# A change to a kernel

A Trainium2 kernel in raw Bass. Each change is traced through the code before it is run; then its result is given, and at the end why.

## The inputs

The reference program's inputs, by name, type and shape:

~~~text
L0_attn_x: float32 [4, 512, 128]
L0_attn_conv1_w: float32 [512, 1, 5]
L0_attn_conv1_b: float32 [512]
L0_attn_conv2_w: float32 [128, 4, 5]
L0_attn_conv2_b: float32 [128]
L0_attn_ln0_g: float32 [128]
L0_attn_ln0_b: float32 [128]
L0_attn_Wq: float32 [4, 128, 128]
L0_attn_bq: float32 [4, 128]
L0_attn_Wk: float32 [4, 128, 128]
L0_attn_bk: float32 [4, 128]
L0_attn_Wv: float32 [4, 128, 128]
L0_attn_bv: float32 [4, 128]
L0_attn_lnA_g: float32 [4, 128]
L0_attn_lnA_b: float32 [4, 128]
L0_attn_W1: float32 [128, 512]
L0_attn_b1: float32 [512]
L0_attn_W2: float32 [512, 128]
L0_attn_b2: float32 [128]
L0_attn_ln2_g: float32 [128]
L0_attn_ln2_b: float32 [128]
L0_ffn_keys: float32 [16, 128]
L0_ffn_w1: float32 [16, 512, 128]
L0_ffn_b1: float32 [16, 512]
L0_ffn_w2: float32 [16, 128, 512]
L0_ffn_b2: float32 [16, 128]
L0_ffn_rw: float32 [16, 128]
L0_ffn_rb: float32 [16]
L0_c: float32 [4, 128]
L0_wmod: float32 [128, 768]
L1_attn_Wq: float32 [128, 32]
L1_attn_Wk: float32 [128, 32]
L1_attn_Wvdown: float32 [128, 32]
L1_attn_Wvup: float32 [32, 128]
L1_ffn_Wqkv: float32 [6, 128, 3072]
L1_ffn_q_scale: float32 [6, 64]
L1_ffn_k_scale: float32 [6, 64]
L1_ffn_Wo: float32 [6, 1024, 128]
L1_ffn_ln_g: float32 [6, 128]
L1_ffn_ln_b: float32 [6, 128]
L1_ffn_W1: float32 [6, 128, 682]
L1_ffn_b1: float32 [6, 682]
L1_ffn_W2: float32 [6, 341, 128]
L1_ffn_b2: float32 [6, 128]
L1_c: float32 [4, 128]
L1_wmod: float32 [128, 768]
~~~

## The kernel

This version passes the check below. Parts that the changes do not touch are left out, as marked.

~~~python
from contextlib import ExitStack
import numpy as np
import concourse.bass as bass
from concourse import mybir
F32 = mybir.dt.float32
BF16 = mybir.dt.bfloat16
I32 = mybir.dt.int32
ALU = mybir.AluOpType
ACT = mybir.ActivationFunctionType
AX_X = mybir.AxisListType.X
ds = bass.ds
D = 128
NB, N = 4, 512
T = NB * N
# ... lines 15 to 23 left out
    def wait(self, mark):
        self.eng.wait_ge(self.sem, self.base + mark)
# ... lines 26 to 32 left out
def rsqrt(dve, ch, y, x, half, tmp, first, op, consts=None):
# ... lines 34 to 68 left out
def norm_tokens(c, dve, ch, out, src, stats, mv, rs, eps, consts=None):
# ... lines 70 to 75 left out
        last = dve.tensor_scalar(out[:, t, :], src[:, t, :], mv[:, t, 0:1], rs[:, 0, t:t + 1],
                                 ALU.subtract, ALU.mult)
# ... lines 78 to 85 left out
    def sb(self, name, shape, dt=F32, keep=False):
        return (self.stack if keep else self.stage).enter_context(self.nc.sbuf_tensor(name, shape, dt))
# ... lines 88 to 97 left out
def wait(eng, sem, value):
    if not isinstance(value, int) or value > 0:
        eng.wait_ge(sem, value)
def shape_constants():
# ... lines 102 to 120 left out
    half = np.arange(0, 64, 2, dtype=np.float32)
# ... lines 122 to 126 left out
    for kind, f in (("q", 8 * scale), ("k", (1.0 / scale).astype(np.float32))):
# ... lines 128 to 150 left out
    both = c.sb("tables_layer", [128, max(width["L0"], width["L1"])], keep=True)
# ... lines 152 to 173 left out
    c.ident_bf = c.sb("ident_bf", [D, D], BF16, keep=True)
    c.band_bf = c.sb("band_bf", [D, 2, 256], BF16, keep=True)
# ... lines 176 to 226 left out
def adaln(c, layer, part, loads=None, yn=None):
    nc, n = c.nc, f"n{layer}{part}_"
    NT = NB * TILES
# ... lines 230 to 233 left out
    rs = c.sb(n + "rs", [128, 3, NT])
# ... lines 235 to 241 left out
    with nc.Block() as block:
# ... lines 243 to 262 left out
        def _(act):
            act.wait_ge(s_rs, call + 1)
            for b in range(2):
                for t in range(TILES):
                    k = b * TILES + t
                    last = act.activation(yn[:, k, :], psX[b][:, 128 * t:128 * t + 128], ACT.Identity,
                                          bias=shift[:, k:k + 1], scale=rs[:, 0, k:k + 1])
# ... lines 270 to 297 left out
def convolutions(c, loads):
    nc = c.nc
    O, K, G, CG = 4, 5, 4, 32
# ... lines 301 to 319 left out
    rs = c.sb("c_rs", [128, 3, TILES])
# ... lines 321 to 327 left out
    with nc.Block() as block:
# ... lines 329 to 341 left out
        def _(act):
            act.wait_ge(s["z"], 1)
            def padded(b):
                wait(act, s["c1"], (b - 1) * G)
                act.activation(hp[b % 2][:, 2:2 + N], c.H[:, b * N:(b + 1) * N], ACT.Copy).then_inc(s["hp"], 1)
# ... lines 347 to 353 left out
            for b in range(NB):
                wait(act, s["c2"], b - 1)
                for g in range(G):
                    act.wait_ge(s["c1"], b * G + g + 1)
                    act.activation(hid[b % 2][:, g, 2:2 + N], psC[g][:, :], ACT.Gelu, bias=cols[:, g:g + 1]).then_inc(s["hid"], 1)
# ... lines 359 to 364 left out
        def _(pe):
            def conv1(b):
                pe.wait_ge(s["hp"], b + 1)
                wait(pe, s["hid"], b * G)
                for k in range(K):
                    for g in range(G):
                        rows = slice(CG * g, CG * g + CG)
# ... lines 372 to 434 left out
def feed_forward(c, w):
# ... lines 436 to 444 left out
    rs = [c.sb(f"f_rs{j}", [128, 4, TILES]) for j in range(2)]
# ... lines 446 to 450 left out
    s = {k: c.sem("f_s_" + k) for k in ("z", "c1", "hh", "o", "y", "tr", "rs", "yn", "back", "ya", "x")}
    s_ch = c.sem("f_s_dve")
    bb = lambda b: slice(b * N, (b + 1) * N)
    with nc.Block() as block:
# ... lines 455 to 495 left out
        def _(act):
            def hidden(b, j):
                wait(act, s["o"], b - 1)
                act.wait_ge(s["c1"], b * C + j + 1)
                act.activation(hh[b % 2][:, j, :], psC[j][:, :], ACT.Gelu, bias=cols[:, j:j + 1]).then_inc(s["hh"], 1)
            def normalised(b):
                act.wait_ge(s["rs"], b + 1)
                wait(act, s["back"], b - 1)
                for t in range(TILES):
                    last = act.activation(yn[b % 2][:, t, :], psN[b % 2][:, 128 * t:128 * t + 128], ACT.Identity,
                                          bias=rs[b % 2][:, 3, t:t + 1], scale=rs[b % 2][:, 0, t:t + 1])
# ... lines 507 to 525 left out
        def _(dve):
# ... lines 527 to 534 left out
            def scales(b):
# ... lines 536 to 546 left out
                dve.scalar_tensor_tensor(out=rs[u][:, 3, :], in0=mv[u][:, :, 0], scalar=-1.0, in1=rs[u][:, 0, :],
                                         op0=ALU.mult, op1=ALU.mult).then_inc(s["rs"], 1)
# ... lines 549 to 558 left out
def linear_attention(c):
    nc = c.nc
    LAYERS, NH, HD = 4, 16, 8
    UN = 2
    wqkv = [c.sb(f"la_wqkv{layer}", [D, 3 * D]) for layer in range(LAYERS)]
    lcols = c.sb("la_cols", [D, 3, LAYERS])
    bias = c.sb("la_bias", [D, 4 * D])
# ... lines 566 to 568 left out
    def loads(sp):
        for layer in range(LAYERS):
            sp.dma_start(wqkv[layer][:, :], c.ins["w_qkv0"][layer]).then_inc(s_w[layer], 16)
            sp.dma_start(bias[32 * layer:32 * layer + 32, :], c.ins["b_kv0"][layer].to_broadcast([32, 4 * D])).then_inc(s_c, 16)
# ... lines 573 to 577 left out
    with ExitStack() as inner:
# ... lines 579 to 595 left out
        rs = [c.sb(f"la_rs{u}", [128, 4, TILES]) for u in range(UN)]
# ... lines 597 to 608 left out
        s_bias, s_ku, s_n, s_r = (c.sem("la_s_chain_" + k) for k in ("bias", "ku", "norm", "rsqrt"))
# ... lines 610 to 630 left out
        with nc.Block() as block:
# ... lines 632 to 635 left out
            def _(pe):
                def step(kind, b, g, layer):
# ... lines 638 to 643 left out
                    elif kind == "kv":
# ... lines 645 to 647 left out
                        rows = slice(32 * layer, 32 * layer + 32)
                        if g == 0:
                            pe.wait_ge(s["b3"], 1)
                        for j in range(2):
                            pe.matmul(psK[u][:, j, :], ones[rows, :], bias3[rows, :], start=True, stop=False,
                                      skip_group_check=True)
# ... lines 654 to 706 left out
            def _(act):
                def step(kind, b, g, layer):
                    u = b % UN
                    halves_of = lambda k: psK[u][:, :, :].rearrange("p j (t k c) -> p (j t) k c", t=2, k=2)[:, :, k, :]
                    if kind == "qg":
                        act.wait_ge(s["q"], g + 1)
                        act.activation(psQ[u][:, :], psQ[u][:, :], ACT.Gelu, bias=lcols[:, 0, layer:layer + 1]).then_inc(s["qg"], 1)
                    elif kind == "qp":
                        wait(act, s["d"], g - 1)
                        act.wait_ge(s["qg"], g + 1)
                        act.activation(qp[u][:, :], psQ[u][:, :], ACT.Identity, bias=c21[:, 0:1]).then_inc(s["qp"], 1)
# ... lines 718 to 723 left out
                    elif kind == "v":
                        wait(act, s["a"], g - 1)
                        act.wait_ge(s["kv"], g + 1)
                        act.activation(vv[u][:, :, :], halves_of(1), ACT.Copy).then_inc(s["v"], 1)
                    elif kind == "k1":
                        wait(act, s["o"], g - 1)
                        act.wait_ge(s["r"], g + 1)
                        act.activation(kvm[u][:, 1, :], psA[:, D:2 * D], ACT.Copy).then_inc(s["k1"], 1)
                    elif kind == "zd":
# ... lines 733 to 735 left out
                        act.activation(z[u][:, 0, :], den, ACT.Identity, bias=c21[:, 1:2]).then_inc(s["zd"], 1)
                    elif kind == "na":
                        wait(act, s["t"], g - 1)
                        act.wait_ge(s["rs"], g + 1)
# ... lines 740 to 743 left out
                    else:
                        act.wait_ge(s["t"], g + 1)
                        act.activation(c.H[:, b * N:(b + 1) * N], psT[:, :], ACT.Identity,
                                       bias=lcols[:, 2, layer:layer + 1], scale=lcols[:, 1, layer:layer + 1]).then_inc(s["h"], 1)
# ... lines 748 to 751 left out
            def _(dve):
                def step(kind, b, g, layer):
# ... lines 754 to 798 left out
                    elif kind == "nb":
                        ch = Chain(dve, s_n, 4, g)
                        dve.wait_ge(s["yr"], g + 1)
                        wait(dve, s["rs"], g - 1)
# ... lines 803 to 821 left out
            def _(pool):
                def step(kind, b, g, layer):
# ... lines 824 to 838 left out
                    else:
# ... lines 840 to 844 left out
                        pool.tensor_tensor(rs[u][:, 3, :], rs[u][:, 1, :], rs[u][:, 0, :], ALU.mult).then_inc(s["rs"], 1)
# ... lines 846 to 852 left out
def experts(c):
    nc = c.nc
    E, TOPK, C, NT = 16, 4, 4, T // 128
# ... lines 856 to 888 left out
    rows = nc.dram_tensor("gate_rows", (E, 1, T), F32).ap()
# ... lines 890 to 897 left out
    def loads(sp):
# ... lines 899 to 902 left out
        sp.dma_start(c.tables_1, c.ins["tables_1_in"]).then_inc(s["tab"], 16)
# ... lines 904 to 909 left out
    with nc.Block() as block:
        @block.sync
        def _(sp):
            sp.wait_ge(s["gT"], 1)
            for b in range(NB):
                sp.dma_start(rows[:, 0, at(b)], gT[32 * b:32 * b + E, :]).then_inc(s["rows"], 16)
            sp.wait_ge(s["rows"], 16 * NB)
            for e in range(E):
# ... lines 918 to 921 left out
                sp.dma_start(gb[e % 2][:, :], rows[e].to_broadcast([128, T])).then_inc(s[f"gb{e % 2}"], 16)
            sp.wait_ge(s["tab"], 16)
        @block.tensor
        def _(pe):
# ... lines 926 to 949 left out
            def logits():
# ... lines 951 to 953 left out
                for b in range(NB):
                    pe.matmul(psY[2][32 * b:32 * b + 32, :], kr[:, b, :], c.H[:, at(b)], start=True, stop=False,
                              skip_group_check=True)
                pe.wait_ge(s["hsq"], NB)
                for b in range(NB):
                    last = pe.matmul(psY[2][32 * b:32 * b + 32, :], nones[:, :], hsq[:, at(b)], start=False, stop=True,
                                     skip_group_check=True)
# ... lines 961 to 986 left out
        def _(act):
            def split_hidden(b):
                act.activation(Hhi[:, at(b)], c.H[:, at(b)], ACT.Copy).then_inc(s["hhi"], 1)
            def split_weights(e):
                act.wait_ge(s[f"we{e % 2}"], (e // 2 + 1) * 32)
                wait(act, s["y"], (e - 1) * NB)
                act.activation(whi[e % 2][:, :, :], raw[e % 2][:, :, :], ACT.Copy).then_inc(s["whi"], 1)
            def gelu(n, j):
# ... lines 995 to 997 left out
                act.activation(hh[b % 2][:, j, :], psH[j][:, :], ACT.Gelu, bias=b1(e, j)).then_inc(s["hh"], 1)
            def round_hidden(n, j):
# ... lines 1000 to 1002 left out
                act.activation(ghi[b % 2][:, j, :], hh[b % 2][:, j, :], ACT.Copy).then_inc(s["ghi"], 1)
# ... lines 1004 to 1007 left out
            for n in range(UNITS):
# ... lines 1009 to 1018 left out
                if n == 1:
                    act.wait_ge(s["lg"], 1)
                    act.activation(gate[:, :, :], lg[:, :, :], ACT.Exp).then_inc(s["exp"], 1)
# ... lines 1022 to 1135 left out
def causal_attention(c):
    nc = c.nc
    DQ = 32
# ... lines 1139 to 1160 left out
    mx = [c.sb(f"a_mx{u}", [128, 2]) for u in range(2)]
    sm = [c.sb(f"a_sm{u}", [128, 2]) for u in range(2)]
    psS = [c.ps(f"a_psS{p}", (128, 2, 512)) for p in range(2)]
    psT = c.ps("a_psT", (128, 2, 512))
    psO = c.ps("a_psO", (128, 2, 512))
    s = {k: c.sem("a_s_" + k) for k in ("fill", "wv", "wve", "q", "qe", "k", "ke", "v", "ve", "s", "left", "diag", "mx", "e", "pr",
                                        "t", "te", "o", "x")}
    s_ch = c.sem("a_s_dve")
    with nc.Block() as block:
# ... lines 1170 to 1175 left out
        def _(pe):
# ... lines 1177 to 1182 left out
            def scores(u):
# ... lines 1184 to 1186 left out
                for j in range(2):
                    rows = slice(DQ * (2 * p + j), DQ * (2 * p + j) + DQ)
# ... lines 1189 to 1191 left out
            def by_keys(u):
                pe.wait_ge(s["pr"], u + 1)
                wait(pe, s["te"], u)
                for j in range(2):
                    for kk in range(TILES):
                        cols = slice(128 * kk, 128 * kk + 128)
                        last = pe.transpose(psT[:, j, cols], pr[u % 2][:, j, cols], c.ident[:, :])
                last.then_inc(s["t"], 1)
            def attend(u):
                t, p = UNITS[u]
                pe.wait_ge(s["te"], u + 1)
# ... lines 1203 to 1209 left out
            pe.matmul(psS[1][:, 1, 0:D], wvd[:, :], wvu[:, :], start=True, stop=True).then_inc(s["wv"], 1)
            for j, done in enumerate(("q", "k")):
                for b in range(NB):
                    last = pe.matmul(psS[0][DQ * b:DQ * b + DQ, j, :], wqk[:, j, :], c.H[:, b * N:(b + 1) * N], start=True,
                                     stop=True, skip_group_check=True)
# ... lines 1215 to 1234 left out
        def _(act):
            def left(u):
                t, p = UNITS[u]
                if t:
                    act.wait_ge(s["s"], u + 1)
                    act.activation(sc[u][:, :, 0:128 * t], psS[p][:, :, 0:128 * t], ACT.Copy, scale=DQ ** -0.5).then_inc(s["left"], 1)
            def exponentials(u):
                act.wait_ge(s["mx"], u + 1)
# ... lines 1243 to 1245 left out
                for j in range(2):
                    last = act.activation(pr[u % 2][:, j, :], sc[u][:, j, :], ACT.Exp, bias=mx[u % 2][:, j:j + 1],
                                          accum_out=sm[u % 2][:, j:j + 1])
                last.then_inc(s["e"], 1)
            def evacuate(u):
                act.wait_ge(s["t"], u + 1)
                wait(act, s["o"], u - 1)
                act.activation(pT[u % 2][:, :, :, :], psT[:, :, :].rearrange("p j (t c) -> p j t c", t=TILES),
                               ACT.Copy).then_inc(s["te"], 1)
            act.wait_ge(s["wv"], 1)
            act.activation(wv[:, :], psS[1][:, 1, 0:D], ACT.Copy).then_inc(s["wve"], 1)
            act.wait_ge(s["q"], 1)
            act.activation(q[:, :], psS[0][:, 0, :], ACT.Copy).then_inc(s["qe"], 1)
            left(0)
            for h in range(2):
                act.wait_ge(s["v"], 2 * h + 2)
                act.activation(v[:, 2 * h:2 * h + 2, :, :],
                               (psT, psO)[h][:, :, :].rearrange("p j (t c) -> p j t c", t=TILES), ACT.Copy).then_inc(s["ve"], 1)
# ... lines 1264 to 1273 left out
        def _(dve):
            ch = Chain(dve, s_ch)
            def diagonal(u):
                t, p = UNITS[u]
                tt = slice(128 * t, 128 * t + 128)
# ... lines 1279 to 1281 left out
                dve.scalar_tensor_tensor(out=sc[u][:, :, tt], in0=psS[p][:, :, tt], scalar=DQ ** -0.5,
                                         in1=c.causal[:, t, tt].unsqueeze(1).to_broadcast([128, 2, 128]),
                                         op0=ALU.mult, op1=ALU.mult).then_inc(s["diag"], 1)
            def maximum(u):
                t, p = UNITS[u]
                w = slice(0, 128 * (t + 1))
# ... lines 1288 to 1291 left out
                ch.link(dve.tensor_reduce(mx[u % 2][:, :], sc[u][:, :, w], AX_X, ALU.max))
                dve.tensor_scalar(mx[u % 2][:, :], mx[u % 2][:, :], -1.0, None, ALU.mult).then_inc(s["mx"], 1)
# ... lines 1294 to 1301 left out
            def result(u):
                t, p = UNITS[u]
                dve.wait_ge(s["o"], u + 1)
                for j in range(2):
                    b = 2 * p + j
                    at = slice(b * N + 128 * t, b * N + 128 * t + 128)
# ... lines 1308 to 1312 left out
            dve.tensor_copy(k[:, :], psS[0][:, 1, :]).then_inc(s["ke"], 1)
# ... lines 1314 to 1324 left out
def windowed_layers(c, out):
    nc = c.nc
    DEPTH, HEADS, DH, WIN = 6, 16, 64, 32
    PAIRS, QB, KEYS = HEADS // 2, 32, 64
    NBLK = 2 * TILES
# ... lines 1330 to 1333 left out
    UP, UR, UV, UE = 24, 16, 2 * TILES, 2 * NBLK
# ... lines 1335 to 1339 left out
    w_o = c.sb("w_o", [D, PAIRS, D])
# ... lines 1341 to 1343 left out
    xs = c.sb("w_xs", [D, N])
    x_hi = [c.sb(f"w_xh{j}", [D, N], F32R) for j in range(2)]
    x_lo = [c.sb(f"w_xl{j}", [D, N], F32R) for j in range(2)]
    sq = c.sb("w_sq", [128, 2, 512])
    ab = c.sb("w_ab", [128, 2, 4, 512])
    bb = c.sb("w_bb", [128, 2, 512])
    nrm = [c.sb(f"w_nrm{j}", [128, 4, 64]) for j in range(2)]
    halves = c.sb("w_halves", [128, 64])
    guesses = c.sb("w_guesses", [128, 64])
    qT = [c.sb(f"w_qT{j}", [128, PAIRS, 128]) for j in range(2)]
    kT = c.sb("w_kT", [128, PAIRS, WIN + N])
    v = [c.tables_1[:, 1024 * t:1024 * (t + 1)] for t in range(2)] + [c.sb(f"w_v{t}", [128, HEADS * DH]) for t in (2, 3)]
    v_even = [c.X[:, 1024 * j:1024 * (j + 1)] for j in range(2)]
    x_dram = nc.dram_tensor("x_stream", (D, T), F32).ap()
    x_back = w_hi[:, 0, 0:T].bitcast(F32)
    pb = [c.sb(f"w_pb{j}", [128, PAIRS, KEYS]) for j in range(2)]
    mx = c.sb("w_mx", [128, PAIRS])
    sm = [c.sb(f"w_sm{j}", [128, PAIRS]) for j in range(2)]
    pT = [c.sb(f"w_pT{j}", [128, 4, 128]) for j in range(2)]
    oT = c.sb("w_oT", [128, PAIRS, N])
    xsf = c.sb("w_xsf", [D, N])
    yn = c.sb("w_yn", [128, TILES, D])
    gg = yn[:, :, :].rearrange("p t c -> p (t c)")
    hh = c.sb("w_hh", [D, 3, N])
    xn = hh[:, 2, :]
    stats = c.sb("w_stats", [128, TILES, 6])
    mv = c.sb("w_mv", [128, TILES, 2])
    rs = c.sb("w_rs", [128, 3, TILES])
# ... lines 1372 to 1378 stand in the diff
    s_norm, s_stats, s_root, s_sum, s_rope = (c.sem("w_s_chain_" + k) for k in ("norm", "stats", "root", "sum", "rope"))
    UD = UR // 2
    def load_scl(sp, layer):
        sp.dma_start(scl[:, layer % 2, :, :].rearrange("p k d -> p (k d)"),
                     c.ins["qk_scales"][:, 4 * DH * layer:4 * DH * (layer + 1)].to_broadcast([128, 4 * DH])
                     ).then_inc(s["scl"], 16)
    def load_out(sp, layer):
        wait(sp, s["f"], (layer * NB - 1) * 10 + 1)
        sp.dma_start(w_o[:, :, :], c.ins["w_o1"][layer]).then_inc(s["wo"], 16)
    def load_tail(sp, layer):
        wait(sp, s["out"], layer * NB)
        sp.dma_start(w_1[:, :], c.ins["w_ff1"][layer]).then_inc(s["wf"], 16)
        sp.dma_start(w_2[:, :, :], c.ins["w_ff2"][layer]).then_inc(s["wf"], 16)
        sp.dma_start(cols[:, :], c.ins["cols_w"][layer]).then_inc(s["wf"], 16)
    def loads(sp):
        sp.dma_start(first, c.ins["w_qkv1"][0]).then_inc(s["wa"], 16)
        load_scl(sp, 0)
        load_scl(sp, 1)
        sp.dma_start(x_dram, c.X[:, :]).then_inc(s["xst"], 16)
        load_out(sp, 0)
        load_tail(sp, 0)
    with ExitStack() as inner:
        outer, c.stage = c.stage, inner
        adaln(c, 1, 1, loads, ab[:, :, :, :].rearrange("p a b c -> p (a b c)")[:, 0:T].rearrange("p (k c) -> p k c", c=D))
# ... lines 1403 to 1405 left out
    psS = c.ps("w_psS", (128, 2, 512))
    psO = c.ps("w_psO", (128, 2, 512))
    psF = c.ps("w_psF")
    def ve_done(t, r):
        return s_ve[t % 2], r * (48, 64)[t % 2] + (16, 32, 48, 64)[t]
    ORDER = {
        "pe": """
            P2.3- T0.3- V2.0- a2--- S0.0- V2.1- T1.0- P3.0- P3.1- T1.1- w2--- T1.2- P3.2- S1.0- T1.3-
            P3.3- wo0-- S2.0- At0.0- V3.0- wo1-- T2.0- V3.1- P0.0 T2.1- S3.0- T2.2- P0.1 At1.0- Av0.0-
            T2.3- tr-- P0.2 T3.0- P0.3 S4.0- At2.0- V0.0 T3.1- Av1.0- T3.2- S5.0- T3.3- V0.1 P1.0 At3.0-
# ... lines 1416 to 1427 stand in the diff
            R3.0- AB3.1- out--- R3.1- Xm1.0- Xd0.0- R3.2- R3.3- AB3.2- Xm2.0- AB3.3- tb0.0 Xd1.0- xf--
            Xd2.0- R0.0 Xm3.0- AB0.0 AB0.1 ls-- R0.1 AB0.2 Xm4.0- R0.2 AB0.3 Xd3.0- R0.3 Xm5.0- ln--
            Xd4.0- R1.0 AB1.0 Xd5.0- R1.1 Xm6.0- AB1.1 AB1.2 Xd6.0- R1.2 R1.3 Xm7.0- AB1.3""",
        "pool": """
            nm2.1-- nm2.2-- Xn1.0-- ad3.2-- nm2.3-- nm3.0-- nm3.1-- Xn2.0-- ad0.0- nm3.2-- nm3.3-- lr---
            ad0.2- Xn3.0-- Xn4.0-- ad1.0- Xn5.0-- ad1.2- Xn6.0-- Ra0.0- nm0.0- Xn7.0-- nm0.1- xl0.0
            nm0.2- ad2.0- nm0.3- wl0.0- ad2.2- nm1.0- nm1.1- nm1.2- nm1.3- ad3.0- Xn0.0- Ra1.0- nm2.0-""",
        "sp": """
            VE2.0-- xd0.0 VE3.0-- wd0.0- t1-- VE0.0- tl- VE1.0- xfd--""",
# ... lines 1437 to 1453 left out
    def make_table(eng, layer, k):
        return eng.tensor_tensor(tabs[:, layer % 2, k, :, :, :].rearrange("p t x d -> p t (x d)"), BASES[k][:, :, :],
                                 scl[:, layer % 2, k:k + 1, :].to_broadcast([128, TILES, DH]), ALU.mult)
    with nc.Block() as block:
        @block.sync
        def _(sp):
            def step(kind, k, j, r, b, layer):
                if kind == "xd":
                    wait(sp, s["out"], r - NB + 1)
                    wait(sp, s["xh"], r)
                    wait(sp, s["xl"], r)
                    sp.dma_start(xs[0:64, :], c.H[0:64, b * N:b * N + N]).then_inc(s["xs"], 16)
                    sp.dma_start(xs[64:128, 1:N], c.H[64:128, b * N:b * N + N - 1]).then_inc(s["xs"], 16)
                elif kind == "wd":
                    if layer < DEPTH - 1:
                        sp.wait_ge(s["wh"], r + 6)
                        sp.wait_ge(s["wl"], r + 6)
                        sp.dma_start(w_raw[:, :], c.ins["w_qkv1"][layer + 1][:, QTR * b:QTR * (b + 1)]).then_inc(s["wd"], 16)
                    if b == NB - 1 and layer < DEPTH - 2:
                        wait(sp, s["tab"], 4 * (layer + 1))
                        load_scl(sp, layer + 2)
                    if r == (DEPTH - 1) * NB + 1:
                        sp.wait_ge(s["p"], (DEPTH - 1) * NB * UP)
                        sp.wait_ge(s["xst"], 16)
                        sp.dma_start(x_back, x_dram).then_inc(s["xst"], 16)
                elif kind == "VE":
                    wait(sp, s["vx"], r * UV + 2 * k + 2)
                    wait(sp, s["av"], r * NBLK + 2 * (k - 2) + 1)
# ... lines 1482 to 1495 left out
            for b in range(NB):
                sp.wait_ge(s["y"], b + 1)
                sp.dma_start(out[:, b * N:(b + 1) * N], c.H[:, b * N:(b + 1) * N]).then_inc(s["xst"], 16)
            sp.wait_ge(s["xst"], 32 + 16 * NB)
        def mm_tail(pe, f, r, layer):
            if f[:2] == "wo":
                half = int(f[2])
                if half == 0:
                    pe.wait_ge(s["wo"], (layer + 1) * 16)
                    pe.wait_ge(s["ot"], (r + 1) * NBLK)
                    wait(pe, s["out"], r)
                for pair in range(4 * half, 4 * half + 4):
                    last = pe.matmul(psF[:, :], w_o[:, pair, :], oT[:, pair, :], start=(pair == 0),
                                     stop=(pair == PAIRS - 1), skip_group_check=True)
                if half == 0:
# ... lines 1511 to 1519 left out
            elif f[0] in "ga":
                k = int(f[1])
                at, m = CH[k]
                if f[0] == "g":
                    pe.wait_ge(s["wf"], (layer + 1) * 48)
                    pe.wait_ge(s["xn"], r + 1)
# ... lines 1526 to 1529 left out
                last = pe.matmul(psF[0:m, :], w_1[:, at:at + m], xn[:, :], start=True, stop=True)
# ... lines 1531 to 1536 left out
        def _(pe):
            psT_free = []
            def free(u, r):
# ... lines 1540 to 1542 left out
                if j < 4:
                    wait(pe, s["ab"], r * UR + 4 * t + j + 1)
                else:
                    wait(pe, s["vx"], r * UV + 2 * t + j - 3)
            def step(kind, k, j, r, b, layer):
                if kind in "PV":
                    at = j if kind == "P" else 4 + j
                    u = 6 * k + at
                    if u == 0:
                        pe.wait_ge(s["wl"], layer * NB + 6 if layer else 1)
                        pe.wait_ge(s["xl"], r + 1)
                    elif r == 0 and k == 0:
                        pe.wait_ge(s["wl"], at + 1)
                    free(u - 2, r)
                    tt, ww = slice(128 * k, 128 * k + 128), slice(512 * at, 512 * at + 512)
# ... lines 1558 to 1562 left out
                elif kind == "T":
                    if psT_free:
                        pe.wait_ge(*psT_free[-1])
                    psT_free.append((s["te"], r * UR + 4 * k + j + 1))
                    pe.wait_ge(s["nm"], r * UR + 4 * k + j + 1)
                    for q in range(4):
                        last = pe.transpose(psT[:, 128 * q:128 * (q + 1)], ab[:, k % 2, j, 128 * q:128 * (q + 1)],
                                            c.ident[:, :])
                    last.then_inc(s["t"], 1)
# ... lines 1572 to 1582 stand in the diff
                            slot = KEYS * (2 * g + n)
                            for c4 in range(4):
                                for h in range(2):
                                    rows = slice(64 * h, 64 * h + 64)
                                    last = pe.matmul(psS[QB * c4:QB * c4 + QB, h, slot:slot + KEYS],
                                                     qT[t % 2][rows, 4 * g + c4, at:at + QB],
                                                     kT[rows, 4 * g + c4, 128 * t + at:128 * t + at + KEYS], start=False,
                                                     stop=True, skip_group_check=True)
                    last.then_inc(s["s"], 1)
                elif kind == "At":
                    if psT_free:
                        pe.wait_ge(*psT_free[-1])
                    psT_free.append((s["pte"], r * NBLK + k + 1))
                    pe.wait_ge(s["pn"], r * NBLK + k + 1)
                    for q in range(4):
                        last = pe.transpose(psT[:, 128 * q:128 * (q + 1)],
                                            pb[k % 2][:, 2 * q:2 * q + 2, :].rearrange("p a b -> p (a b)"), c.ident[:, :])
                    last.then_inc(s["pt"], 1)
                elif kind == "Av":
                    t = k // 2
                    if k % 2:
                        pe.wait_ge(s["vx"], r * UV + 2 * t + 2)
# ... lines 1605 to 1608 left out
                    wait(pe, s["ot"], r * NBLK + k)
                    pe.wait_ge(s["pte"], r * NBLK + k + 1)
                    for h in range(2):
                        for c4 in range(4):
                            for g in range(2):
                                for n in range(2):
                                    rows, head = slice(64 * n, 64 * n + 64), 2 * (4 * g + c4) + h
                                    last = pe.matmul(psO[64 * g:64 * g + 64, n, QB * (4 * h + c4):QB * (4 * h + c4 + 1)],
                                                     vals[rows, head * DH:(head + 1) * DH],
                                                     pT[k % 2][rows, 2 * h + g, QB * c4:QB * c4 + QB], start=True, stop=True,
                                                     skip_group_check=True)
                    last.then_inc(s["av"], 1)
# ... lines 1621 to 1626 stand in the diff
            def step(kind, k, j, r, b, layer):
                i = 4 * k + j if kind != "F" else 0
                if kind == "xh":
                    wait(act, s["p"], (r - 1) * UP)
                    act.wait_ge(s["xs"], (r + 1) * 32)
                    act.activation(x_hi[r % 2][:, :], xs[:, :], ACT.Copy).then_inc(s["xh"], 1)
                elif kind == "wh":
                    if layer < DEPTH - 1:
                        wait(act, s["p"], layer * NB * UP)
                        act.wait_ge(s["wd"], (r + 1) * 16)
                        act.activation(w_hi[:, (layer + 1) % 2, QTR * b:QTR * (b + 1)], w_raw[:, :],
                                       ACT.Copy).then_inc(s["wh"], 1)
                elif kind == "Sq":
                    wait(act, s["rs"], r * UR + i - 1)
                    act.wait_ge(s["p"], r * UP + 6 * k + j + 1)
                    act.activation(sq[:, i % 2, :], psP[j % 2][:, :], ACT.Square).then_inc(s["sq"], 1)
                elif kind == "Ve":
                    wait(act, s["av"], (r - 1) * NBLK + 2 * k + 2)
# ... lines 1645 to 1648 left out
                    act.activation(v[k][:, 512 * j:512 * (j + 1)], psP[j % 2][:, :], ACT.Copy).then_inc(s["vx"], 1)
                elif kind == "Te":
                    src = psT[:, :].rearrange("p (a b) -> p a b", a=4)
                    if j < 2:
                        wait(act, s["s"], r * NBLK + 2 * k - 2)
                        act.wait_ge(s["t"], r * UR + i + 1)
                        last = act.activation(qT[k % 2][:, 4 * j:4 * j + 4, :], src, ACT.Copy)
                    else:
                        wait(act, s["s"], (r - 1) * NBLK + min(2 * k + 2, NBLK - 1) + 1)
                        act.wait_ge(s["t"], r * UR + i + 1)
                        last = act.activation(kT[:, 4 * (j - 2):4 * (j - 2) + 4, WIN + 128 * k:WIN + 128 * (k + 1)],
                                              src, ACT.Copy)
                    last.then_inc(s["te"], 1)
                elif kind == "Xe":
                    wait(act, s["pt"], r * NBLK + k - 1)
                    act.wait_ge(s["mx"], r * NBLK + k + 1)
                    for q in range(4):
                        n = 4 * j + q
# ... lines 1667 to 1672 stand in the diff
                    act.activation(pT[k % 2][:, :, :], psT[:, :].rearrange("p (a b) -> p a b", a=4),
                                   ACT.Copy).then_inc(s["pte"], 1)
                elif kind == "Ot":
                    if k == 0:
                        wait(act, s["f"], (r - 1) * 10 + 1)
                    act.wait_ge(s["av"], r * NBLK + k + 1)
                    where = oT[:, :, 128 * (k // 2):128 * (k // 2) + 128].rearrange("p a (n w q) -> p n w a q", n=2, w=2)
                    act.activation(where[:, :, k % 2, :, :], psO[:, :, 0:QB * PAIRS].rearrange("p n (a q) -> p n a q", q=QB),
                                   ACT.Copy).then_inc(s["ot"], 1)
                elif k == "xn":
                    act.wait_ge(s["wf"], (layer + 1) * 48)
                    act.wait_ge(s["f"], r * 10 + 3)
                    act.activation(xn[:, :], psF[:, :], ACT.Identity, bias=cols[:, 1:2],
                                   scale=cols[:, 0:1]).then_inc(s["xn"], 1)
                else:
# ... lines 1688 to 1690 left out
                    act.activation(gg[0:m, :], psF[0:m, :], ACT.Gelu, bias=cols[0:m, 5 + n:6 + n]).then_inc(s["gg"], 1)
            act.wait_ge(s["z"], 1)
            act.wait_ge(s["wa"], 16)
            for at in range(6):
                ww = slice(512 * at, 512 * at + 512)
                act.activation(w_hi[:, 0, ww], first[:, ww], ACT.Copy).then_inc(s["wh"], 1)
            turns(act, "act", step)
        @block.vector
        def _(dve):
            def step(kind, k, j, r, b, layer):
                i = 4 * k + j if kind != "F" else 0
                if kind == "tb":
                    if layer < DEPTH - 1:
                        if b == 0:
                            dve.wait_ge(s["scl"], 16 * (layer + 2))
                        make_table(dve, layer + 1, b).then_inc(s["tab"], 1)
                elif kind == "AB":
                    src = psP[j % 2][:, :].rearrange("p (h x d) -> p h x d", x=2, d=32)
                    tab = [tabs[:, layer % 2, 2 * (j // 2) + n, k:k + 1, :, :].to_broadcast([128, 8, 2, 32]) for n in range(2)]
                    if b == 0 and i == 0:
                        dve.wait_ge(s["tab"], 4 * (layer + 1))
                    wait(dve, s["t"], r * UR + i - 7)
                    flat, turned = ab[:, k % 2, j, :], bb[:, i % 2, :]
                    halves_of = [m.rearrange("p (h x d) -> p h x d", x=2, d=32) for m in (flat, turned)]
                    if j % 2 == 0:
                        wait(dve, s["ad"], r * UD + i // 2)
                        dve.wait_ge(s["sq"], r * UR + i + 1)
                        dve.tensor_tensor(halves_of[0], src, tab[0], ALU.mult)
                        dve.tensor_tensor(halves_of[1], src[:, :, ::-1, :], tab[1], ALU.mult).then_inc(s["ab"], 1)
                    else:
                        ch = Chain(dve, s_rope, 2, r * UD + i // 2)
                        dve.wait_ge(s["sq"], r * UR + i + 1)
                        ch.link(dve.tensor_tensor(halves_of[1], src[:, :, ::-1, :], tab[1], ALU.mult))
                        ch.link(dve.tensor_tensor(src, src, tab[0], ALU.mult))
                        ch.end()
                        dve.tensor_tensor(flat, psP[j % 2][:, :], turned, ALU.add).then_inc(s["ab"], 1)
                elif kind == "R":
                    if k % 2 == 0 and j == 0:
                        wait(dve, s["nm"], (r - 1) * UR + 8 * (k // 2) + 8)
                    dve.wait_ge(s["sq"], r * UR + i + 1)
                    dve.tensor_reduce(nrm[k // 2][:, 0, 8 * (i % 8):8 * (i % 8) + 8], sq[:, i % 2, :].rearrange(
                        "p (h d) -> p h d", d=DH), AX_X, ALU.add).then_inc(s["rs"], 1)
                elif kind == "Xm":
                    dve.wait_ge(s["s"], r * NBLK + k + 1)
                    dve.tensor_reduce(mx[:, :].rearrange("p (h a) -> p h a", h=2),
                                      psS[:, :, 0:4 * KEYS].rearrange("p h (a b) -> p h a b", b=KEYS), AX_X,
                                      ALU.max, negate=True).then_inc(s["mx"], 1)
                elif kind == "Xd":
                    ch = Chain(dve, s_sum, 1, r * NBLK + k)
                    dve.wait_ge(s["e"], r * UE + 2 * k + 2)
                    wait(dve, s["pn"], r * NBLK + k - 1)
                    ch.link(dve.tensor_reduce(sm[k % 2][:, :], pb[k % 2][:, :, :], AX_X, ALU.add))
                    ch.end()
                    dve.reciprocal(sm[k % 2][:, :], sm[k % 2][:, :]).then_inc(s["r"], 1)
                elif k == "xf":
                    dve.wait_ge(s["f"], r * 10 + 1)
                    wait(dve, s["out"], r)
                    dve.tensor_tensor(c.H[:, ds(b * N, N)], psF[:, :], c.H[:, ds(b * N, N)], ALU.add).then_inc(s["xf"], 1)
# ... lines 1749 to 1757 left out
                elif k == "ln":
                    dve.wait_ge(s_root, (r + 1) * 12)
                    for t in range(TILES):
                        last = dve.tensor_scalar(yn[:, t, :], psF[:, 128 * t:128 * (t + 1)], mv[:, t, 0:1], rs[:, 0, t:t + 1],
# ... lines 1762 to 1768 left out
                else:
# ... lines 1770 to 1772 left out
                    if layer == DEPTH - 1:
                        dve.wait_ge(s["xst"], 32)
# ... lines 1775 to 1779 left out
            dve.wait_ge(s["scl"], 32)
            for k in range(4):
                make_table(dve, 0, k).then_inc(s["tab"], 1)
            for at in range(6):
                ww = slice(512 * at, 512 * at + 512)
                dve.wait_ge(s["wh"], at + 1)
                dve.tensor_tensor(w_lo[:, 0, ww], first[:, ww], w_hi[:, 0, ww], ALU.subtract).then_inc(s["wl"], 1)
# ... lines 1787 to 1789 left out
        def _(pool):
            pool.memset(xs[:, 0:1], 0.0)
# ... lines 1792 to 1795 left out
            pool.wait_ge(s["xst"], 16)
# ... lines 1797 to 1799 left out
            def step(kind, k, j, r, b, layer):
                i = 4 * k + j if kind != "F" else 0
                a = ab[:, k % 2, j % 4, :] if kind != "F" else None
                if kind == "xl":
                    wait(pool, s["p"], (r - 1) * UP)
                    pool.wait_ge(s["xh"], r + 1)
                    pool.tensor_tensor(x_lo[r % 2][:, :], xs[:, :], x_hi[r % 2][:, :], ALU.subtract).then_inc(s["xl"], 1)
                elif kind == "wl":
                    if layer < DEPTH - 1:
                        pool.wait_ge(s["wh"], r + 7)
                        wait(pool, s["p"], layer * NB * UP)
                        pool.tensor_tensor(w_lo[:, (layer + 1) % 2, QTR * b:QTR * (b + 1)], w_raw[:, :],
                                           w_hi[:, (layer + 1) % 2, QTR * b:QTR * (b + 1)],
                                           ALU.subtract).then_inc(s["wl"], 1)
                elif kind == "ad":
                    pool.wait_ge(s["ab"], r * UR + i + 1)
                    pool.tensor_tensor(a, a, bb[:, i % 2, :], ALU.add).then_inc(s["ad"], 1)
                elif kind == "nm":
                    if j % 2 == 0:
                        pool.wait_ge(s["ad"], r * UD + i // 2 + 1)
                    else:
                        pool.wait_ge(s["ab"], r * UR + i + 1)
                    pool.wait_ge(s_norm, (r * 2 + k // 2 + 1) * 12)
                    a = a.rearrange("p (h d) -> p h d", d=DH)
                    pool.tensor_tensor(a, a, nrm[k // 2][:, 1, 8 * (i % 8):8 * (i % 8) + 8].unsqueeze(2).to_broadcast(
                        [128, 8, DH]), ALU.mult).then_inc(s["nm"], 1)
                elif kind == "Ra":
                    nn = nrm[k]
                    ch = Chain(pool, s_norm, 12, r * 2 + k)
                    pool.wait_ge(s["rs"], r * UR + 8 * k + 8)
                    rsqrt_simple(pool, ch, nn[:, 1, :], nn[:, 0, :], nn[:, 2, :], nn[:, 3, :], 1e-24, ALU.max)
                    ch.end()
                elif k == "lr":
                    ch = Chain(pool, s_root, 12, r)
                    pool.wait_ge(s_stats, (r + 1) * 2 * TILES)
                    rsqrt_simple(pool, ch, rs[:, 0, :], mv[:, :, 1], rs[:, 1, :], rs[:, 2, :], 1e-5, ALU.add)
                    ch.end()
                else:
                    pool.wait_ge(s["r"], r * NBLK + k + 1)
                    p = pb[k % 2][:, :, :]
                    pool.tensor_tensor(p, p, sm[k % 2][:, :].unsqueeze(2).to_broadcast([128, PAIRS, KEYS]),
                                       ALU.mult).then_inc(s["pn"], 1)
# ... lines 1842 to 1856 left out
def layouts(i):
    A = lambda n: np.asarray(i["L0_attn_" + n])
    E = lambda n: np.asarray(i["L0_ffn_" + n])
# ... lines 1860 to 1918 left out
~~~

## The check

Each version is built for the chip and then run in the instruction-level simulator with its race detector on. The run must end, and the outputs must be finite and agree with the reference within bounds. A version can fail by a data race, a semaphore race, a deadlock, NaN or inf, wrong values, a read of memory that it has not written, or a refusal by the build. The simulator fills memory that was never written with NaN and refuses most reads of bytes that still belong to an earlier tile.

## Change 1, to the kernel above

~~~diff
--- before.py
+++ after.py
@@ -1372,7 +1372,7 @@
     tabs = c.sb("w_tabs", [128, 2, 4, TILES, 2, 32])
     scl = c.sb("w_scl", [128, 2, 4, DH])
     first = oT[:, 0:6, :].rearrange("p a b -> p (a b)")
-    names = ("wa", "wf", "wo", "tab", "scl", "z", "xst", "wd", "wh", "wl", "xh", "xl", "y", "xs", "p", "sq", "ab", "rs", "ad", "nm", "t", "te", "vx", "s", "mx", "e", "r", "pn",
+    names = ("wa", "wf", "wo", "tab", "scl", "z", "xst", "bw", "wd", "wh", "wl", "xh", "xl", "y", "xs", "p", "sq", "ab", "rs", "ad", "nm", "t", "te", "vx", "s", "mx", "e", "r", "pn",
              "pt", "pte", "av", "ot", "f", "xf", "xsf", "yn", "xn", "gg", "hh", "out")
     s = {k: c.sem("w_s_" + k) for k in names}
     s_ve = [c.sem(f"w_s_ve{j}") for j in range(2)]
@@ -1416,12 +1416,12 @@
             P1.1 Av2.0- S6.0- At4.0- P1.2 back-- Av3.0- At5.0- P1.3 g0-- S7.0- Av4.0- V1.0 a0-- At6.0-
             V1.1 P2.0 g1-- Av5.0- T0.0 P2.1 a1-- At7.0- Av6.0- T0.1 P2.2 g2-- T0.2 Av7.0-""",
         "act": """
-            Xe3.0-- Te2.3-- Xe3.1-- Sq0.2- Te3.0-- Sq0.3- Ot0.0-- Pt2.0-- Xe4.0-- Te3.1-- Xe4.1--
-            Te3.2-- Ve0.0- Te3.3-- Ot1.0-- Ve0.1- Sq1.0- Xe5.0-- Xe5.1-- Sq1.1- Pt3.0-- Ot2.0-- xh0.0
-            Pt4.0-- Xe6.0-- Sq1.2- xn--- Xe6.1-- Pt5.0-- Sq1.3- Ot3.0-- gg0--- Xe7.0-- Ve1.0- Xe7.1--
+            Xe3.0-- Te2.3-- Xe3.1-- Bw3.0-- Sq0.2- Te3.0-- Sq0.3- Ot0.0-- Pt2.0-- Xe4.0-- Te3.1-- Xe4.1-- Bw4.0--
+            Te3.2-- Ve0.0- Te3.3-- Ot1.0-- Ve0.1- Sq1.0- Xe5.0-- Xe5.1-- Bw5.0-- Sq1.1- Pt3.0-- Ot2.0-- xh0.0
+            Pt4.0-- Xe6.0-- Sq1.2- xn--- Xe6.1-- Bw6.0-- Pt5.0-- Sq1.3- Ot3.0-- gg0--- Xe7.0-- Ve1.0- Xe7.1-- Bw7.0--
             Pt6.0-- Ot4.0-- Ve1.1- gg1--- Sq2.0- Te0.0- Ot5.0-- Sq2.1- Pt7.0-- Te0.1- Ot6.0-- Sq2.2-
             wh0.0- gg2--- Te0.2- Sq2.3- Ot7.0-- Te0.3- Ve2.0- Ve2.1- Te1.0- Sq3.0- Xe0.0- Te1.1- Sq3.1-
-            Xe0.1- Te1.2- Sq3.2- Sq3.3- Te1.3- Xe1.0- Xe1.1- Pt0.0- Ve3.0- Xe2.0- Xe2.1- Te2.0- Ve3.1-
+            Xe0.1- Bw0.0- Te1.2- Sq3.2- Sq3.3- Te1.3- Xe1.0- Xe1.1- Bw1.0- Pt0.0- Ve3.0- Xe2.0- Xe2.1- Bw2.0- Te2.0- Ve3.1-
             Sq0.0 Te2.1- Te2.2- Sq0.1 Pt1.0-""",
         "dve": """
             h0--- Xd7.0-- R2.0- AB2.0- h1--- AB2.1- R2.1- AB2.2- AB2.3- R2.2- R2.3- Xm0.0- h2--- AB3.0-
@@ -1572,11 +1572,7 @@
                 elif kind == "S":
                     t, e = k // 2, k % 2
                     pe.wait_ge(s["te"], r * UR + 4 * t + 4)
-                    wait(pe, s["e"], r * UE + 2 * k)
-                    for h in range(2):
-                        rows = slice(64 * h, 64 * h + QB)
-                        pe.matmul(psS[:, h, 0:4 * KEYS], c.ident_bf[rows, :], c.band_bf[rows, min(k, 1), :], start=True,
-                                  stop=False, skip_group_check=True)
+                    wait(pe, s["bw"], r * NBLK + k)
                     for g in range(2):
                         for n in range(2):
                             at = QB * (e + 2 * n)
@@ -1621,6 +1617,10 @@
                 else:
                     mm_tail(pe, k, r, layer)
             pe.wait_ge(s["z"], 2)
+            for h in range(2):
+                rows = slice(64 * h, 64 * h + QB)
+                pe.matmul(psS[:, h, 0:4 * KEYS], c.ident_bf[rows, :], c.band_bf[rows, 0, :], start=True, stop=False,
+                          skip_group_check=True)
             turns(pe, "pe", step)
         @block.scalar
         def _(act):
@@ -1667,6 +1667,10 @@
                         last = act.activation(pb[k % 2][:, n, :], psS[:, j, KEYS * q:KEYS * (q + 1)], ACT.Exp,
                                               bias=mx[:, n:n + 1])
                     last.then_inc(s["e"], 1)
+                elif kind == "Bw":
+                    act.wait_ge(s["e"], r * UE + 2 * k + 2)
+                    act.activation(psS[:, :, 0:4 * KEYS], c.band_bf[:, 0 if k == NBLK - 1 else 1, :].unsqueeze(1).to_broadcast(
+                        [128, 2, 4 * KEYS]), ACT.Copy).then_inc(s["bw"], 1)
                 elif kind == "Pt":
                     wait(act, s["av"], r * NBLK + k - 1)
                     act.wait_ge(s["pt"], r * NBLK + k + 1)
~~~

### Trace

1. The diff, hunk by hunk.
 - Names: adds semaphore `"bw"` to the windowed stage's dict.
 - `ORDER["act"]`: adds eight turns, `Bw0.0` to `Bw7.0`, each directly after `Xe k.1` with the same number of dashes.
 - PE `S`: removes `wait(pe, s["e"], r * UE + 2 * k)` and the two band matmuls with `start=True`; adds `wait(pe, s["bw"], r * NBLK + k)`.
 - PE prologue: two matmuls, `start=True`, from `ident_bf` and `band_bf[rows, 0, :]` into `psS[:, h, 0:256]`, after `z >= 2`.
 - ACT step: new kind `Bw`, waiting on `e`, writing `psS[:, :, 0:256]` from `band_bf`, incrementing `bw`.

2. Parsing and order. `Xe3.1--` gives kind `Xe`, k 3, j 1, so `Bw3.0--` gives kind `Bw`, k 3, j 0. The new `elif kind == "Bw"` stands before `Pt`. A two-letter dotted kind is already the form of `Te`, `Ot`, `Sq`. The body of `turns` is left out; the new words have the shape of their neighbours. All eight k values occur once: 3, 4, 5, 6, 7 with two dashes, 0, 1, 2 with one. Along the pipeline this is ascending k within a round, as for `Xe`.

3. Counts. `NBLK = 2 * TILES` is 8 and `UE = 2 * NBLK` is 16. `Xe` increments `e` once per (k, j), so after `Xe k.1` of round r it is 16r + 2k + 2, exactly what `Bw` waits for. After `Bw k`, `bw` is 8r + k + 1.
 - First trip: `S0`, r = 0, waits for 0, which `wait` skips; it uses the prologue's band.
 - `S1`, r = 0, waits for 1, given by `Bw0`.
 - Middle: `S5`, r = 3, waits for 29, and `Bw4`, r = 3, gives 24 + 5 = 29.
 - Round border: `S0`, r = 1, waits for 8, given by `Bw7` of r = 0.
 - Last: `S7`, r = 23, waits for 191, given by `Bw6`. `Bw7` then raises it to 192, with no reader.
 The counts agree.

4. Which band? The old code took `min(k, 1)`. `Bw k` prepares block k + 1: index 1 for k from 0 to 6, and index 0 for k = 7, whose successor is block 0 of the next round. The prologue uses index 0. The selection is the same.

5. Can a wait close a circle? `Bw k` waits only on `e` from the ACT turn just before it. `S(k+1)` formerly waited for that same `e` value, so it now waits for one further ACT instruction that needs nothing else. No new edge from ACT back to PE appears, and the circle does not exist.

6. Does the removed `e` wait protect more than psS? `Xe k` finishes reading `mx` before `Xm k+1` rewrites it: `Xm k+1` waits for `s`, raised by `S(k+1)`, behind `bw`, behind `e` of `Xe k`. The new wait implies the old.

7. Is psS ever touched by two engines at once?
 - ACT `Bw k` against DVE `Xm k`: `Xm` increments `mx` on its finish, `Xe k` waits for it, and `Bw` waits for `Xe`'s `e`.
 - `Bw k` against ACT's own reads: the `e` wait covers both j, with increments on the last activation of each half and ACT a strict FIFO.
 - `Bw k` against PE `S(k+1)`: `bw`.
 - `Bw k` against PE `S k`: `s`, then `mx`, then `e`.
 - Prologue matmuls against the first `Bw`: they precede `S0` on PE, where matmuls complete in program order, and `s` follows.
 Each pair has a chain.

8. Do scores now add to the ACT data? This is the sharp question, as the score matmuls carry `start=False`. The Trainium skill (PSUM) states that ScalarE writes neither set nor clear the written bits, and that a matmul without the first flag adds where a bit is set. `psS` is `(128, 2, 512)` fp32, so each h fills one 2 KiB bank. The prologue output covers 128 partitions and columns 0 to 255 of both banks, clearing then setting their bits. Score slots are 0, 64, 128, 192, each 64 wide: columns 0 to 255, on partitions 32 c4. All lie inside. A later `start=True` in these banks would clear them, but the printed matmuls and transposes aim at `psO`, `psT`, `psF`; P and V read back through `psP`. The bits stay set through 24 rounds, so a nonzero seed survives. The skill's caution that only 0 is safe concerns bits whose state is unknown; here it is known.

9. Is the written value equal per partition? Old: partition m gets the sum over k of `ident_bf[64h + k, m] * band_bf[64h + k, :]`, 32 rows. All four c4 groups need a mask, so `ident_bf` must repeat a 32-wide identity, giving `band[m % 32]`. New: partition m gets `band_bf[m, sel, :]` directly. This demands that rows 32 to 63 and 96 to 127 of `band_bf` also hold the tiled band. The old code read only rows 0 to 31 and 64 to 95. The tile is declared `[D, 2, 256]` with 128 partitions, but its fill is among omitted lines, so it can neither be confirmed nor refuted here. No printed line shows it short.

10. Legality. ACT reads a bf16 SBUF operand with a zero step over two halves, shape `[128, 2, 256]`, and writes fp32 PSUM, a 4-byte dtype as the skill requires. The two-bank free pattern is the form of existing `halves_of` and `psT` reads. bf16 to fp32 by Copy is exact, as the identity product was.

11. Prologue operands. `ident_bf` and `band_bf` are kept tiles from earlier blocks. The two matmuls use row tiles 0 and 64 into different banks, so the row-tile collision the skill warns of does not arise. One semaphore more: the total cannot be formed from the printed lines.

12. Weighing. No fault follows from the printed lines. The riskiest access is the ACT write of all 128 rows followed by `start=False`; the prologue's `start=True` closes the bits and `wait(pe, s["bw"], r * NBLK + k)` closes the order. The residual doubt is the content of `band_bf` rows not read before. The forecast is a pass.

Verdict before the run: it passes the check (chance of passing: 77 in 100).

### Result

The version passed the check.

## Why change 1 passed

A near version failed with a data race:

~~~text
PsumBankConflict: PSUM bank conflict (core 0): PE WRITE(w_psS) and the earlier Activation READ(w_psS) both use PSUM bank 4, partitions 0-31, and nothing orders them: the earlier instruction is Activation instruction #887 and engine PE is only synchronized with Activation instructions through #882.
Prior Instruction I-30278 : ACT Activation out=[dt.float32@w_pb0_set+448:[[512, 128], [1, 64]]] in=[dt.float32@w_psS_set+704:[[1024, 128], [1, 64]], dt.float32@w_mx0_set+7:[[8, 128], [1, 1]], 1, 0] func=ActivationFunctionType.Exp  update:S[w_s_e]++1
[cut]
~~~

From that version to this one (the hunks that bear on the fault; 3 others are left out):

~~~diff
--- before.py
+++ after.py
@@ -1573,9 +1573,9 @@
                     t, e = k // 2, k % 2
                     pe.wait_ge(s["te"], r * UR + 4 * t + 4)
-                    wait(pe, s["bw"], r * NBLK + k - 1)
+                    wait(pe, s["bw"], r * NBLK + k)
                     for g in range(2):
                         for n in range(2):
                             at = QB * (e + 2 * n)
-                            slot = KEYS * (4 * e + 2 * g + n)
+                            slot = KEYS * (2 * g + n)
                             for c4 in range(4):
                                 for h in range(2):
@@ -1665,12 +1665,10 @@
                     for q in range(4):
                         n = 4 * j + q
-                        slot = KEYS * (4 * (k % 2) + q)
-                        last = act.activation(pb[k % 2][:, n, :], psS[:, j, slot:slot + KEYS], ACT.Exp,
-                                              bias=mx[k % 2][:, n:n + 1])
+                        last = act.activation(pb[k % 2][:, n, :], psS[:, j, KEYS * q:KEYS * (q + 1)], ACT.Exp,
+                                              bias=mx[:, n:n + 1])
                     last.then_inc(s["e"], 1)
                 elif kind == "Bw":
                     act.wait_ge(s["e"], r * UE + 2 * k + 2)
-                    half = slice(4 * KEYS * (k % 2), 4 * KEYS * (k % 2 + 1))
-                    act.activation(psS[:, :, half], c.band_bf[:, 0 if k == NBLK - 2 else 1, :].unsqueeze(1).to_broadcast(
+                    act.activation(psS[:, :, 0:4 * KEYS], c.band_bf[:, 0 if k == NBLK - 1 else 1, :].unsqueeze(1).to_broadcast(
                         [128, 2, 4 * KEYS]), ACT.Copy).then_inc(s["bw"], 1)
                 elif kind == "Pt":
~~~

The easiest place to break is PE's write of the next block's scores into `psS` while ACT still reads or seeds the same bank. `wait(pe, s["bw"], r * NBLK + k)` closes it. `S(k+1)` then needs `Bw k`, and `Bw k` waits for `e` at `16r + 2k + 2`, the value reached when both `Xe` halves of block k have finished.

The near version shows what that line prevents. It waited for `r * NBLK + k - 1` and used `KEYS * (4 * e + 2 * g + n)`, so alternate blocks used different columns. `S(k+1)` then needed only `Bw k-1`, not `Xe k`. The message's ACT read at `w_psS_set+704` is 512 + 192, meaning j = 1, q = 3 and an even k, the last `Exp` of that block. The PE write is likely the next block's scores, in columns 256 to 511 of the same bank. PE was synchronized only through #882, and the read is #887.

The deciding rule comes from the message and the PSUM page: between two engines that nothing orders, a bank is guarded per 32-partition quadrant, whatever columns are touched. The seed itself survives because the prologue's `start=True` sets the written bits over columns 0 to 255 of both banks, and later score matmuls use `start=False`. No run on a chip is shown.

The trace in hindsight. The forecast was right. Steps 3 and 7 decided it: the `bw` counts, and the chain from `Xe k` through `e` and `Bw k` to `S(k+1)`. 

Step 9 rested on the omitted fill of `band_bf`, and the pass settles for the simulator that the rows not read before hold usable values. Step 8 rested on printed writers only, with some PE lines left out, and the pass agrees that the bits stay set. Step 2 relied on the omitted body of `turns`, and step 11 left the semaphore total open. The build accepted both.

To carry over. When a PSUM seed moves from PE to ACT, or a PE wait on a PSUM buffer is replaced, check that the new wait still implies the last read of the whole bank, since disjoint columns do not separate engines, and that the written bits are set where the `start=False` matmuls land.
